# A change to a kernel

A Trainium2 kernel in Tile for eight cores. Each change is traced through the code before it is run; then its result is given, and at the end why.

## The inputs

From the reference program:

~~~python
kernel_name = 'mk_xattn_ffn_d1_seqx_r8_0a059a'
~~~

The reference program's inputs, by name, type and shape, before any split over the cores:

~~~text
x: bfloat16 [4, 256, 256]
ctx_1024: bfloat16 [4, 256, 128]
L0_xattn_in_proj_w: bfloat16 [256, 128]
L0_xattn_conv_w: bfloat16 [256, 4]
L0_xattn_conv_b: bfloat16 [256]
L0_xattn_x_proj_w: bfloat16 [40, 256]
L0_xattn_dt_proj_w: bfloat16 [256, 8]
L0_xattn_dt_proj_b: bfloat16 [256]
L0_xattn_A_log: bfloat16 [256, 16]
L0_xattn_D: bfloat16 [256]
L0_ffn_Wg: bfloat16 [256, 8]
L0_ffn_w1: bfloat16 [8, 256, 1024]
L0_ffn_w2: bfloat16 [8, 1024, 256]
~~~

## The kernel

This version passes the check below. Lines that stand in the diff are not repeated here, as marked.

~~~python
from concourse import mybir
import concourse.bass as bass
ALU = mybir.AluOpType
ACT = mybir.ActivationFunctionType
ENG = mybir.EngineType
BF = mybir.dt.bfloat16
F32 = mybir.dt.float32
RG = [list(range(8))]
AX = mybir.AxisListType.X
def input_shard_spec():
    batch = ("core_a", "core_b")
    return {
        "x": (batch, None, None),
        "ctx_1024": (batch, None, None),
        "L0_xattn_dt_proj_w": ("hbm", None),
        "L0_xattn_dt_proj_b": ("hbm",),
        "L0_xattn_A_log": ("hbm", None),
        "L0_xattn_D": ("hbm",),
        "L0_ffn_w1": (("core_a", "core_b", "hbm"), None, None),
# ... lines 20 to 39 stand in the diff
    ones = sb.tile([128, 256], BF, name="ones")
    V.memset(ones[:], 1.0)
    P.affine_select(out=ident[:], in_=ones[:, 0:128], compare_op=ALU.is_equal, fill=0.0, base=0, pattern=[[-1, 128]], channel_multiplier=1)
    ctx_sb = sb.tile([128, 2, 128], BF, name="ctx_sb")
    nc.sync.dma_start(out=ctx_sb[:], in_=ctx[0].rearrange("(t p) d -> p t d", p=128))
    ip = sb.tile([128, 2, 128], BF, name="ip")
# ... lines 46 to 164 stand in the diff
    pbc = ps.tile([128, 2, 256], F32, name="pbc", tag="bc", bufs=3)
    for j in range(2):
        for t in range(2):
            T.matmul(pbc[:, j, :], xpr[:, t, j].rearrange("p a n -> p (a n)"), u[:, t, :], start=(t == 0), stop=(t == 1))
    dtbf = sb.tile([128, 1], F32, name="dtbf")
    V.tensor_copy(dtbf[:], dtb[:])
    vb = sb.tile([128, 256], F32, name="vb")
    dl = sb.tile([128, 256], BF, name="dl")
# ... lines 173 to 325 stand in the diff
        for b in range(4):
# ... lines 327 to 341 stand in the diff
        cum = sb.tile([128, 4 * NCH], F32, name="cum")
        V.tensor_tensor_scan(cum[:], onesf[:], mflat, 0.0, ALU.mult, ALU.add)
        mb = sb.tile([128, 4 * NCH], BF, name="mb")
        V.tensor_copy(mb[:], mflat)
        cb2 = sb.tile([128, 4 * NCH], BF, name="cb2")
        V.tensor_tensor(cb2[:], cum[:], mflat, op=ALU.subtract)
        pp = ps.tile([128, 4 * NCH], F32, name="pp", tag="y", bufs=1)
# ... lines 349 to 397 stand in the diff
    def block(i):
# ... lines 399 to 406 stand in the diff
            S.activation(dst, src, ACT.Copy, scale=gf[:, b, c:c + 1])
        else:
            V.tensor_scalar(dst, src, gf[:, b, c:c + 1], None, op0=ALU.mult)
    def total(i):
        c, bs = pieces[i]
        n = 32 * len(bs)
        pf = ps.tile([128, n], F32, name="pf", tag="y", bufs=1)
# ... lines 414 to 428 stand in the diff
    down(1, 0, po)
    capacity()
    for b in range(4):
        gate(0, b, ct[0][:, b, :], "V")
    send(0)
    down(1, 1, po)
    gate(1, 0, po[:, 0, :], "V")
    gate(1, 1, po[:, 1, :], "A")
    send(1)
    po = ps.tile([128, 2, 256], F32, name="po", tag="out", bufs=2)
    down(1, 2, po)
    total(0)
    down(1, 3, po)
    gate(1, 2, po[:, 0, :], "V")
    gate(1, 3, po[:, 1, :], "A")
    send(2)
    total(1)
    total(2)
~~~

## The check

Each version is built for the chip and then run in the instruction-level simulator with its race detector on. The run must end, and the outputs must be finite and agree with the reference within bounds. A version can fail by a data race, a semaphore race, a deadlock, NaN or inf, wrong values, a read of memory that it has not written, or a refusal by the build. The simulator fills memory that was never written with NaN and refuses most reads of bytes that still belong to an earlier tile. Tile gives a tile its slot at its first write; tiles of one tag take their slots in the order in which the code first writes them, while other ready work may be reordered; a deadlock over slots is found when the kernel is built. The race detector takes semaphore waits and drains, with what follows from them, as order. Queue order serves between TensorE's matmuls and transposes, except in the row-tile case below; on another engine it does not order a compute instruction's write after an earlier compute instruction's read, whatever the distance. It also counts as data races, when nothing orders them, two engines on one PSUM bank and 32-partition quadrant, reads included; two matmuls from different row tiles of one tiling mode into one bank and quadrant; and two Pool instructions in which different Q7 cores both read or both write the same 16 partitions, the cores being counted from each operand's start partition. A wait on an engine's compute instruction covers its earlier compute instructions. Most reads of SBUF or PSUM bytes last written under another tensor's name are refused, padding included.

## Change 1, to the kernel above

~~~diff
--- before.py
+++ after.py
@@ -20,20 +20,22 @@
         "L0_ffn_w2": (("core_a", "core_b", "hbm"), None, None),
     }
 NCH = 2
-LC = 256 // NCH
 CAP = 320.0
 EPS = 1e-5
+CHUNKS = [(0, 64, 8), (64, 64, 8), (128, 128, 4)]
+GROUPS = [(0, 0), (0, 8), (1, 0), (1, 8), (2, 0), (2, 4), (2, 8), (2, 12)]
 def kernel(tc, ins, outs):
     nc = tc.nc
     with tc.sbuf_pool(name="sb", bufs=1) as sb, tc.sbuf_pool(name="wk", bufs=2) as wk, tc.psum_pool(name="ps", bufs=1) as ps:
-        every = [sb.tile([128, 8, LC], BF, name=f"every{c}") for c in range(NCH)]
+        ev01 = sb.tile([128, 2, 8, 64], BF, name="ev01")
+        ev2 = sb.tile([128, 8, 128], BF, name="ev2")
         widths = [128, 64, 64]
         red = [sb.tile([128, 8, n], BF, name=f"red{i}") for i, n in enumerate(widths)]
         fin = [sb.tile([128, 8, n], BF, name=f"fin{i}") for i, n in enumerate(widths)]
-        with tc.collective(replica_groups=RG, shared_outs=[t[:] for t in every + red + fin], sems=NCH + 6) as cc:
+        with tc.collective(replica_groups=RG, shared_outs=[t[:] for t in [ev01, ev2] + red + fin], sems=9) as cc:
             with tc.manual_schedule(engines={ENG.PE, ENG.DVE, ENG.Activation, ENG.Pool, ENG.SP}):
-                body(tc, nc, ins, outs[0], sb, wk, ps, cc, every, red, fin)
-def body(tc, nc, ins, out, sb, wk, ps, cc, every, red, fin):
+                body(tc, nc, ins, outs[0], sb, wk, ps, cc, ev01, ev2, red, fin)
+def body(tc, nc, ins, out, sb, wk, ps, cc, ev01, ev2, red, fin):
     x, ctx = ins["x"], ins["ctx_1024"]
     V, S, T, P = nc.vector, nc.scalar, nc.tensor, nc.gpsimd
     ident = sb.tile([128, 128], BF, name="ident")
@@ -46,119 +48,128 @@
     nc.scalar.dma_start(out=ip[:], in_=ins["L0_xattn_in_proj_w"].rearrange("(t p) d -> p t d", p=128))
     cw = sb.tile([128, 2, 4], BF, name="cw")
     nc.scalar.dma_start(out=cw[:], in_=ins["L0_xattn_conv_w"].rearrange("(t p) k -> p t k", p=128))
-    hs_ = nc.sync.partition_id() % 2
-    xr = sb.tile([128, 256], BF, name="xr")
-    nc.sync.dma_start(out=xr[:], in_=x[0, bass.ds(hs_ * 128, 128), :])
+    al = sb.tile([128, 16], BF, name="al")
+    nc.sync.dma_start(out=al[:], in_=ins["L0_xattn_A_log"][:, :])
+    xf = sb.tile([128, 2, 256], BF, name="xf")
+    nc.sync.dma_start(out=xf[:], in_=x[0].rearrange("(t p) d -> p t d", p=128))
     xp = sb.tile([40, 256], BF, name="xp")
-    nc.scalar.dma_start(out=xp[:], in_=ins["L0_xattn_x_proj_w"][:, :])
+    nc.sync.dma_start(out=xp[:], in_=ins["L0_xattn_x_proj_w"][:, :])
     cb = sb.tile([128, 2], BF, name="cb")
     nc.sync.dma_start(out=cb[:], in_=ins["L0_xattn_conv_b"].rearrange("(t p) -> p t", p=128))
     dtw = sb.tile([128, 8], BF, name="dtw")
-    nc.scalar.dma_start(out=dtw[:], in_=ins["L0_xattn_dt_proj_w"][:, :])
+    nc.sync.dma_start(out=dtw[:], in_=ins["L0_xattn_dt_proj_w"][:, :])
     dtb = sb.tile([128, 1], BF, name="dtb")
     nc.sync.dma_start(out=dtb[:], in_=ins["L0_xattn_dt_proj_b"].rearrange("(p o) -> p o", o=1))
-    al = sb.tile([16, 128], BF, name="al")
-    nc.sync.dma_start(out=al[:], in_=ins["L0_xattn_A_log"].rearrange("(t a) n -> t (a n)", t=16))
+    w1 = sb.tile([128, 2, 1024], BF, name="w1")
+    nc.sync.dma_start(out=w1[:], in_=ins["L0_ffn_w1"][0].rearrange("(t p) f -> p t f", p=128))
     dv = sb.tile([128, 1], BF, name="dv")
     nc.sync.dma_start(out=dv[:], in_=ins["L0_xattn_D"].rearrange("(p o) -> p o", o=1))
-    xc = sb.tile([128, 2, 128], BF, name="xc")
-    nc.sync.dma_start(out=xc[:], in_=x[0].rearrange("(t p) d -> p t d", p=128)[:, :, bass.ds(hs_ * 128, 128)])
     wg = sb.tile([128, 2, 8], BF, name="wg")
     nc.sync.dma_start(out=wg[:], in_=ins["L0_ffn_Wg"].rearrange("(t p) k -> p t k", p=128))
-    w1 = sb.tile([128, 2, 1024], BF, name="w1")
-    nc.sync.dma_start(out=w1[:], in_=ins["L0_ffn_w1"][0].rearrange("(t p) f -> p t f", p=128))
     w2 = sb.tile([128, 8, 256], BF, name="w2")
     nc.sync.dma_start(out=w2[:], in_=ins["L0_ffn_w2"][0].rearrange("(t p) d -> p t d", p=128))
+    S.preload_act_table_set("natural_log_exp_and_others")
+    an = sb.tile([128, 16], BF, name="an")
+    S.activation(an[:], al[:], ACT.Exp)
     S.preload_act_table_set("silu_and_others")
     wps = ps.tile([128, 256], F32, name="wps", tag="y", bufs=1)
     def keep_busy(n):
         for _ in range(n):
             T.matmul(wps[:], ones[:, 0:128], ones[:], start=True, stop=True)
     pidt = nc.tensor.partition_id()
-    keep_busy(8)
-    sel = sb.tile([128, 2048], BF, name="sel")
+    keep_busy(4)
+    pid = nc.vector.partition_id()
+    cwf = sb.tile([128, 8], F32, name="cwf")
+    dg = sb.tile([128, 8, 128], BF, name="dg")
+    cen = sb.tile([128, 128], BF, name="cen")
+    V.memset(cen[:], 1.0 / 256)
+    ncen = sb.tile([128, 128], BF, name="ncen")
+    V.memset(ncen[:], -1.0 / 256)
+    xin = sb.tile([128, 2, 4 + 256], BF, name="xin")
+    V.memset(xin[:, :, 0:4], 0.0)
+    wgx = sb.tile([128, 2, 9], BF, name="wgx")
+    V.memset(wgx[:], 1.0 / 256)
+    onesf = sb.tile([128, 4 * NCH], F32, name="onesf")
+    V.memset(onesf[:], 1.0)
     zb = sb.tile([128, 248], BF, name="zb")
     P.memset(zb[:], 1.0)
     P.affine_select(out=zb[:], in_=zb[:], compare_op=ALU.is_ge, fill=0.0, base=1920, pattern=[[-16, 248]], channel_multiplier=1)
     P.affine_select(out=zb[:], in_=zb[:], compare_op=ALU.is_ge, fill=0.0, base=15 - 1920, pattern=[[16, 248]], channel_multiplier=-1)
     ust = sb.tile([128, 128], BF, name="ust")
     P.affine_select(out=ust[:], in_=ones[:, 0:128], compare_op=ALU.is_gt, fill=0.0, base=0, pattern=[[1, 128]], channel_multiplier=-1)
-    pid = nc.vector.partition_id()
-    cen = sb.tile([128, 128], BF, name="cen")
-    V.memset(cen[:], 1.0 / 256)
-    ncen = sb.tile([128, 128], BF, name="ncen")
-    V.memset(ncen[:], -1.0 / 256)
-    cT = sb.tile([128, 256], BF, name="cT")
-    xin = sb.tile([128, 2, 4 + 256], BF, name="xin")
-    V.memset(xin[:, :, 0:4], 0.0)
-    wgx = sb.tile([128, 2, 9], BF, name="wgx")
-    V.memset(wgx[:], 1.0 / 256)
-    onesf = sb.tile([128, 4 * NCH], F32, name="onesf")
-    V.memset(onesf[:], 1.0)
-    epsc = sb.tile([128, 1], F32, name="epsc")
-    V.memset(epsc[:], EPS)
-    W = LC + 2
-    dA = [sb.tile([128, 16, W], F32, name=f"dA{c}") for c in range(NCH)]
-    db = [sb.tile([128, 16, W], F32, name=f"db{c}") for c in range(NCH)]
-    hh = [sb.tile([128, 16, W], BF, name=f"hh{c}") for c in range(NCH)]
-    V.tensor_copy(sel[:].rearrange("p (e n) -> p e n", n=16), ident[:].unsqueeze(2).broadcast_to([128, 128, 16]))
+    dA, db, hh = [], [], []
+    for s, (_, w, _) in enumerate(CHUNKS):
+        dA.append(sb.tile([128, 16, w + 2], F32, name=f"dA{s}"))
+        db.append(sb.tile([128, 16, w + 2], BF, name=f"db{s}"))
+        hh.append(sb.tile([128, 16, w + 2], BF, name=f"hh{s}"))
+        P.memset(dA[s][:, :, 0:2], 0.0)
+        P.memset(db[s][:, :, 0:2], 0.0)
+    sel = sb.tile([128, 128, 16], BF, name="sel")
+    selA = sb.tile([128, 128, 16], BF, name="selA")
+    idw = ident[:].unsqueeze(2).broadcast_to([128, 128, 16])
     idc = sb.tile([128, 128], BF, name="idc")
     V.tensor_tensor(idc[:], ident[:], cen[:], op=ALU.subtract)
     pt = ps.tile([128, 256], BF, name="pt", tag="pre", bufs=2)
     for t in range(2):
         T.transpose(pt[:, t * 128:(t + 1) * 128], ctx_sb[:, t, :], ident[:])
-    keep_busy(1)
+    cT = sb.tile([128, 256], BF, name="cT")
     V.tensor_copy(cT[:], pt[:])
     pip = ps.tile([128, 256], BF, name="pip", tag="pre", bufs=2)
     for t in range(2):
         T.transpose(pip[:, t * 128:(t + 1) * 128], ip[:, t, :], ident[:])
+    V.tensor_copy(cwf[:], cw[:].rearrange("p t k -> p (t k)"))
     ipT = sb.tile([128, 256], BF, name="ipT")
     V.tensor_copy(ipT[:], pip[:])
-    cwf = sb.tile([128, 8], F32, name="cwf")
-    V.tensor_copy(cwf[:], cw[:].rearrange("p t k -> p (t k)"))
-    dg = sb.tile([128, 8, 128], BF, name="dg")
-    keep_busy(2)
+    keep_busy(1)
     pxi = [ps.tile([128, 256], F32, name=f"pxi{t}", tag="bc", bufs=3) for t in range(2)]
     for t in range(2):
         T.matmul(pxi[t][:], ipT[:, t * 128:(t + 1) * 128], cT[:], start=True, stop=True)
-    px = ps.tile([128, 2, 40], BF, name="px", tag="pre", bufs=2)
-    for t in range(2):
-        T.transpose(px[:, t, :], xp[:, t * 128:(t + 1) * 128], ident[0:40, 0:40])
     for i in range(4):
         V.tensor_scalar(dg[:, i, :], ident[:], cwf[:, i:i + 1], None, op0=ALU.mult)
+    S.copy(xin[:, 1, 4:], pxi[1][:])
+    V.tensor_copy(xin[:, 0, 4:], pxi[0][:])
     for i in range(4, 8):
-        P.tensor_scalar(dg[:, i, :], ident[:], cwf[:, i:i + 1], None, op0=ALU.mult)
-    for c in range(NCH):
-        P.memset(dA[c][:, :, 0:2], 0.0)
-        P.memset(db[c][:, :, 0:2], 0.0)
-    S.copy(xin[:, 0, 4:], pxi[0][:])
-    S.copy(xin[:, 1, 4:], pxi[1][:])
+        V.tensor_scalar(dg[:, i, :], ident[:], cwf[:, i:i + 1], None, op0=ALU.mult)
+    px = ps.tile([128, 2, 40], BF, name="px", tag="pre", bufs=2)
+    for t in range(2):
+        T.transpose(px[:, t, :], xp[:, t * 128:(t + 1) * 128], ident[0:40, 0:40])
     pd = ps.tile([8, 128], BF, name="pd", tag="pre", bufs=2)
     T.transpose(pd[:], dtw[:], ident[:])
-    xpr = sb.tile([128, 2, 2, 8, 16], BF, name="xpr")
+    xr = sb.tile([128, 256], BF, name="xr")
+    V.tensor_copy(xr[:].unsqueeze(1), xf[:, bass.ds(pid % 2, 1), :])
+    st = sb.tile([128, 6], F32, name="st")
+    V.bn_stats(st[:], xr[:])
+    mv = sb.tile([128, 2], F32, name="mv")
+    V.bn_aggr(mv[:], st[:])
+    zr = sb.tile([128, 1], F32, name="zr")
+    zm = sb.tile([128, 1], F32, name="zm")
+    P.tensor_scalar(zr[:], mv[:, 1:2], EPS, -0.5, op0=ALU.add, op1=ALU.pow)
     dtT = sb.tile([8, 128], BF, name="dtT")
     V.tensor_copy(dtT[:], pd[:])
-    for t in range(2):
-        V.tensor_copy(xpr[:, t], px[:, t, 8:40].rearrange("p (j n) -> p j n", j=2).unsqueeze(2).broadcast_to([128, 2, 8, 16]))
     pu = [ps.tile([128, 256], F32, name=f"pu{t}", tag="out", bufs=2) for t in range(2)]
     u = sb.tile([128, 2, 256], BF, name="u")
     wdt = sb.tile([128, 2, 128], BF, name="wdt")
+    sz = sb.tile([128, 256], F32, name="sz")
+    xpr = sb.tile([128, 2, 2, 8, 16], BF, name="xpr")
+    pdt = ps.tile([128, 2, 128], F32, name="pdt", tag="bc", bufs=3)
     for t in range(2):
         for k in range(4):
             T.matmul(pu[t][:], dg[:, t * 4 + k, :], xin[:, t, k + 1:k + 257], start=(k == 0), stop=(k == 3))
         S.activation(u[:, t, :], pu[t][:], ACT.Silu, bias=cb[:, t:t + 1])
         if t == 0:
-            pdt = ps.tile([128, 2, 128], F32, name="pdt", tag="bc", bufs=3)
             for t_ in range(2):
                 T.matmul(pdt[:, t_, :], xp[0:8, t_ * 128:(t_ + 1) * 128], dtT[:], start=True, stop=True)
-            V.tensor_copy(wdt[:], pdt[:])
+    V.scalar_tensor_tensor(zm[:], mv[:, 0:1], -1.0, zr[:], op0=ALU.mult, op1=ALU.mult)
+    for t in range(2):
+        V.tensor_copy(xpr[:, t], px[:, t, 8:40].rearrange("p (j n) -> p j n", j=2).unsqueeze(2).broadcast_to([128, 2, 8, 16]))
+    V.tensor_copy(wdt[:], pdt[:])
+    S.activation(sz[:], xr[:], ACT.Silu, scale=zr[:], bias=zm[:])
     S.preload_act_table_set("natural_log_exp_and_others")
-    st = sb.tile([128, 6], F32, name="st")
-    V.bn_stats(st[:], xr[:])
-    mv = sb.tile([128, 2], F32, name="mv")
-    V.bn_aggr(mv[:], st[:])
-    pa = ps.tile([128, 16], BF, name="pa", tag="pre", bufs=2)
-    T.transpose(pa[:], al[:], ident[0:16, 0:16])
+    V.tensor_tensor(selA[:], idw, an[:].unsqueeze(1).broadcast_to([128, 128, 16]), op=ALU.mult)
+    pxt = ps.tile([128, 256], BF, name="pxt", tag="pre", bufs=2)
+    for t in range(2):
+        T.transpose(pxt[:, t * 128:(t + 1) * 128], xf[:, t, bass.ds((pidt % 2) * 128, 128)], ident[:])
+    xT = sb.tile([128, 256], BF, name="xT")
     pdl = ps.tile([128, 256], F32, name="pdl", tag="out", bufs=2)
     for t in range(2):
         T.matmul(pdl[:], wdt[:, t, :], u[:, t, :], start=(t == 0), stop=(t == 1))
@@ -173,153 +184,140 @@
     du = sb.tile([128, 256], BF, name="du")
     uo = sb.tile([128, 256], BF, name="uo")
     bc = sb.tile([128, 2, 256], BF, name="bc")
-    an = sb.tile([128, 16], F32, name="an")
-    def cols(c):
-        return slice(c * LC, (c + 1) * LC)
-    def delta_a(c):
-        V.tensor_scalar(vb[:, cols(c)], pdl[:, cols(c)], dtbf[:], 30.0, op0=ALU.add, op1=ALU.min)
-        S.activation(vb[:, cols(c)], vb[:, cols(c)], ACT.Exp)
-        S.activation(vb[:, cols(c)], vb[:, cols(c)], ACT.Ln, bias=1.0)
-    def delta_b(c):
-        V.scalar_tensor_tensor(dl[:, cols(c)], pdl[:, cols(c)], dtbf[:], vb[:, cols(c)], op0=ALU.add, op1=ALU.max)
-        V.tensor_tensor(du[:, cols(c)], dl[:, cols(c)], uo[:, cols(c)], op=ALU.mult)
-    S.activation(an[:], pa[:], ACT.Exp)
-    delta_a(0)
+    def half(c):
+        return slice(c * 128, (c + 1) * 128)
+    def delta_v(c):
+        V.tensor_scalar(vb[:, half(c)], pdl[:, half(c)], dtbf[:], 30.0, op0=ALU.add, op1=ALU.min)
+    def delta_s(c):
+        S.activation(vb[:, half(c)], vb[:, half(c)], ACT.Exp)
+        S.activation(vb[:, half(c)], vb[:, half(c)], ACT.Ln, bias=1.0)
+    def delta_u(c):
+        V.scalar_tensor_tensor(dl[:, half(c)], pdl[:, half(c)], dtbf[:], vb[:, half(c)], op0=ALU.add, op1=ALU.max)
+        V.tensor_tensor(du[:, half(c)], dl[:, half(c)], uo[:, half(c)], op=ALU.mult)
+    delta_v(0)
+    delta_s(0)
+    V.tensor_copy(uo[:].unsqueeze(1), u[:, bass.ds(pid % 2, 1), :])
+    V.tensor_copy(bc[:, 0, :], pbc[:, 0, :])
+    V.tensor_copy(sel[:], idw)
     keep_busy(2)
-    V.tensor_copy(uo[:].unsqueeze(1), u[:, bass.ds(pid % 2, 1), :])
-    V.tensor_scalar(an[:], an[:], -1.0, None, op0=ALU.mult)
-    V.tensor_copy(bc[:, 0, :], pbc[:, 0, :])
-    delta_b(0)
-    x2 = [sb.tile([128, LC], BF, name=f"x2_{c}") for c in range(NCH)]
-    pys = {}
-    hcs = {}
-    def bcast_dA(c, g):
-        pdb = ps.tile([128, 4, LC], F32, name="pdb", tag="bc", bufs=3)
-        for t in range(4 * g, 4 * g + 4):
-            T.matmul(pdb[:, t - 4 * g, :], sel[:, t * 128:(t + 1) * 128], dl[:, cols(c)], start=True, stop=True)
-        for t in range(4 * g, 4 * g + 4):
-            S.activation(dA[c][:, t, 2:], pdb[:, t - 4 * g, :], ACT.Exp, scale=an[:, t:t + 1])
-    def bcast_du(c, g):
-        pdu = ps.tile([128, 4, LC], F32, name="pdu", tag="bc", bufs=3)
-        for t in range(4 * g, 4 * g + 4):
-            T.matmul(pdu[:, t - 4 * g, :], sel[:, t * 128:(t + 1) * 128], du[:, cols(c)], start=True, stop=True)
-        return pdu
-    def scan_group(c, g, pdu):
-        s = slice(4 * g, 4 * g + 4)
-        if c:
-            V.tensor_copy(db[c][:, s, 1:2], hh[c - 1][:, s, W - 1:W])
-        V.tensor_tensor(db[c][:, s, 2:], pdu[:], bc[:, 0, cols(c)].unsqueeze(1).broadcast_to([128, 4, LC]), op=ALU.mult)
-        V.tensor_tensor_scan(hh[c][:, s, :].rearrange("p t l -> p (t l)"), dA[c][:, s, :].rearrange("p t l -> p (t l)"), db[c][:, s, :].rearrange("p t l -> p (t l)"), 0.0, ALU.mult, ALU.add)
-        hc = wk.tile([128, 4, LC], BF, name="hc", bufs=3)
-        eng = P if g < 3 else V
-        eng.tensor_tensor(hc[:], hh[c][:, s, 2:], bc[:, 1, cols(c)].unsqueeze(1).broadcast_to([128, 4, LC]), op=ALU.mult)
-        hcs[c, g] = hc
-    def y_group(c, g):
-        if g == 0:
-            py = ps.tile([128, LC], F32, name="py", tag="y", bufs=1)
-            pys[c] = py
-            T.matmul(py[:], dd[:], uo[:, cols(c)], start=True, stop=False)
-        for t in range(4 * g, 4 * g + 4):
-            T.matmul(pys[c][:], zb[:, 120 - 8 * t:248 - 8 * t], hcs[c, g][:, t - 4 * g, :], start=False, stop=(t == 15))
-    def finish_x2(c):
-        ym = wk.tile([128, LC], F32, name="ym")
-        V.tensor_tensor(ym[:], pys[c][:], sz[:, cols(c)], op=ALU.mult)
-        V.tensor_tensor(x2[c][:], ym[:], xT[:, cols(c)], op=ALU.add)
-        inc = cc.remote_dma_broadcast_einops(every[c][:], x2[c][:], remote_sem=cc.sems[c], repeat="R p f -> S p R f")
-        cc.wait_inc(cc.sems[c], inc, acquire=[every[c][:]])
+    delta_u(0)
+    dd = sb.tile([128, 128], BF, name="dd")
+    dvf = sb.tile([128, 1], F32, name="dvf")
+    x2 = [sb.tile([128, 128], BF, name=f"x2_{c}") for c in range(NCH)]
+    pys, hcs, pdus = {}, {}, {}
+    def gr(g):
+        s, t0 = GROUPS[g]
+        l0, w, nt = CHUNKS[s]
+        return s, t0, nt, l0, w
+    def bc_dA(g):
+        s, t0, nt, l0, w = gr(g)
+        pdb = ps.tile([128, nt, w], F32, name="pdb", tag="bc", bufs=3)
+        for t in range(t0, t0 + nt):
+            T.matmul(pdb[:, t - t0, :], selA[:, t * 8:(t + 1) * 8, :].rearrange("p e n -> p (e n)"), dl[:, l0:l0 + w], start=True, stop=True)
+        return pdb
+    def ex_dA(g, pdb):
+        s, t0, nt, l0, w = gr(g)
+        S.activation(dA[s][:, t0:t0 + nt, 2:], pdb[:], ACT.Exp, scale=-1.0)
+    def bc_du(g):
+        s, t0, nt, l0, w = gr(g)
+        pdu = ps.tile([128, nt, w], F32, name="pdu", tag="bc", bufs=3)
+        for t in range(t0, t0 + nt):
+            T.matmul(pdu[:, t - t0, :], sel[:, t * 8:(t + 1) * 8, :].rearrange("p e n -> p (e n)"), du[:, l0:l0 + w], start=True, stop=True)
+        pdus[g] = pdu
+    def ev_du(g):
+        s, t0, nt, l0, w = gr(g)
+        d = wk.tile([128, nt, w], BF, name="dub", bufs=3)
+        S.copy(d[:], pdus[g][:])
+        pdus[g] = d
+    def bm(g):
+        s, t0, nt, l0, w = gr(g)
+        V.tensor_tensor(db[s][:, t0:t0 + nt, 2:], pdus[g][:], bc[:, 0, l0:l0 + w].unsqueeze(1).broadcast_to([128, nt, w]), op=ALU.mult)
+    def scan(g):
+        s, t0, nt, l0, w = gr(g)
+        r = slice(t0, t0 + nt)
+        if s:
+            wp = CHUNKS[s - 1][1] + 2
+            V.tensor_copy(db[s][:, r, 1:2], hh[s - 1][:, r, wp - 1:wp])
+        V.tensor_tensor_scan(hh[s][:, r, :].rearrange("p t l -> p (t l)"), dA[s][:, r, :].rearrange("p t l -> p (t l)"), db[s][:, r, :].rearrange("p t l -> p (t l)"), 0.0, ALU.mult, ALU.add)
+    def cm(g, eng):
+        s, t0, nt, l0, w = gr(g)
+        hc = wk.tile([128, nt, w], BF, name="hc", bufs=3)
+        eng.tensor_tensor(hc[:], hh[s][:, t0:t0 + nt, 2:], bc[:, 1, l0:l0 + w].unsqueeze(1).broadcast_to([128, nt, w]), op=ALU.mult)
+        hcs[g] = hc
+    def ysum(g):
+        s, t0, nt, l0, w = gr(g)
+        if t0 == 0:
+            pys[s] = ps.tile([128, w], F32, name="py", tag="y", bufs=1)
+            T.matmul(pys[s][:], dd[:], uo[:, l0:l0 + w], start=True, stop=False)
+        for t in range(t0, t0 + nt):
+            T.matmul(pys[s][:], zb[:, 120 - 8 * t:248 - 8 * t], hcs[g][:, t - t0, :], start=False, stop=(t == 15))
+    every = [ev01[:, 0], ev01[:, 1], ev2[:]]
+    def finish_x2(s):
+        l0, w, _ = CHUNKS[s]
+        xs = x2[l0 // 128][:, l0 % 128:l0 % 128 + w]
+        ym = wk.tile([128, w], F32, name="ym")
+        V.tensor_tensor(ym[:], pys[s][:], sz[:, l0:l0 + w], op=ALU.mult)
+        V.tensor_tensor(xs, ym[:], xT[:, l0:l0 + w], op=ALU.add)
+        inc = cc.remote_dma_broadcast_einops(every[s], xs, remote_sem=cc.sems[s], repeat="R p f -> S p R f")
+        cc.wait_inc(cc.sems[s], inc, acquire=[every[s]])
     w1c = sb.tile([128, 2, 1024], BF, name="w1c")
     def center(t, q):
         pc = ps.tile([128, 512], F32, name="pc", tag="pre", bufs=2)
         T.matmul(pc[:], idc[:], w1[:, t, q * 512:(q + 1) * 512], start=True, stop=False)
         T.matmul(pc[:], ncen[:], w1[:, 1 - t, q * 512:(q + 1) * 512], start=False, stop=True)
         S.copy(w1c[:, t, q * 512:(q + 1) * 512], pc[:])
-    dd = sb.tile([128, 128], BF, name="dd")
-    dvf = sb.tile([128, 1], F32, name="dvf")
-    xT = sb.tile([128, 256], BF, name="xT")
-    zr = sb.tile([128, 1], F32, name="zr")
-    zm = sb.tile([128, 1], F32, name="zm")
-    zn = sb.tile([128, 256], F32, name="zn")
-    sz = sb.tile([128, 256], F32, name="sz")
-    for g in range(4):
-        bcast_dA(0, g)
-        pdu = bcast_du(0, g)
-        if g == 0:
-            V.tensor_copy(bc[:, 1, :], pbc[:, 1, :])
-            V.tensor_copy(dvf[:], dv[:])
-            V.tensor_scalar(dd[:], ident[:], dvf[:], None, op0=ALU.mult)
+    hs = [sb.tile([128, 8, 4, 128], BF, name=f"hs{c}") for c in range(NCH)]
+    ct = [sb.tile([128, 4, 256], BF, name=f"ct{c}") for c in range(NCH)]
+    def rhs(s, t):
+        return every[s].rearrange("p (b t) l -> p t b l", t=2)[:, t]
+    def relu(dst, src, eng):
+        if eng == "A":
+            S.activation(dst, src, ACT.Relu)
         else:
-            y_group(0, g - 1)
-        scan_group(0, g, pdu)
-        if g == 0:
-            S.activation(zr[:], mv[:, 1:2], ACT.Ln, bias=epsc[:])
-            S.activation(zr[:], zr[:], ACT.Exp, scale=-0.5)
-            V.scalar_tensor_tensor(zm[:], mv[:, 0:1], -1.0, zr[:], op0=ALU.mult, op1=ALU.mult)
-        if g == 1:
-            P.tensor_scalar(zn[:], xr[:], zr[:], zm[:], op0=ALU.mult, op1=ALU.add)
-            S.activation(sz[:], zn[:], ACT.Exp, scale=-1.0)
-            S.activation(sz[:], sz[:], ACT.Ln, bias=1.0)
-            S.activation(sz[:], sz[:], ACT.Exp, scale=-1.0)
-            P.tensor_tensor(sz[:], sz[:], zn[:], op=ALU.mult)
-            pxt = ps.tile([128, 256], BF, name="pxt", tag="pre", bufs=2)
+            V.tensor_scalar(dst, src, 0.0, None, op0=ALU.max)
+    def up01(s, fp, eng="A"):
+        ph = ps.tile([128, 2, 4, 64], F32, name="ph", tag="pre", bufs=2)
+        for j in range(2):
+            f = 2 * fp + j
             for t in range(2):
-                T.transpose(pxt[:, t * 128:(t + 1) * 128], xc[:, t, :], ident[:])
-            S.copy(xT[:], pxt[:])
-        if g == 2:
-            delta_a(1)
-            delta_b(1)
-    center(0, 0)
-    center(1, 0)
-    y_group(0, 3)
-    finish_x2(0)
-    center(0, 1)
-    center(1, 1)
-    pg = ps.tile([128, 2, 8], F32, name="pg", tag="pre", bufs=2)
-    for t in range(2):
-        T.matmul(pg[:, t, :], idc[:], wg[:, t, :], start=True, stop=False)
-        T.matmul(pg[:, t, :], ncen[:], wg[:, 1 - t, :], start=False, stop=True)
-    S.copy(wgx[:, :, 0:8], pg[:])
-    hs = [sb.tile([128, 8, 4 * LC], BF, name=f"hs{c}") for c in range(NCH)]
-    ct = [sb.tile([128, 4, 256], BF, name=f"ct{c}") for c in range(NCH)]
-    def up(c, f, eng):
-        ph = ps.tile([128, 4, LC], F32, name="ph", tag="pre", bufs=2)
+                T.matmul(ph[:, j], w1c[:, t, f * 128:(f + 1) * 128], rhs(s, t), start=(t == 0), stop=(t == 1))
+        relu(hs[0][:, 2 * fp:2 * fp + 2, :, s * 64:(s + 1) * 64], ph[:], eng)
+    def up2(f, eng="A"):
+        ph = ps.tile([128, 4, 128], F32, name="ph", tag="pre", bufs=2)
         for t in range(2):
-            T.matmul(ph[:], w1c[:, t, f * 128:(f + 1) * 128], every[c][:].rearrange("p (b t) l -> p t b l", t=2)[:, t], start=(t == 0), stop=(t == 1))
-        src = ph[:].rearrange("p b l -> p (b l)")
-        if eng == "A":
-            S.activation(hs[c][:, f, :], src, ACT.Relu)
-        else:
-            V.tensor_scalar(hs[c][:, f, :], src, 0.0, None, op0=ALU.max)
+            T.matmul(ph[:], w1c[:, t, f * 128:(f + 1) * 128], rhs(2, t), start=(t == 0), stop=(t == 1))
+        relu(hs[1][:, f], ph[:], eng)
     def down(c, b, po):
         for f in range(8):
-            T.matmul(po[:, b % 2, :], hs[c][:, f, b * LC:(b + 1) * LC], w2[:, f, :], start=(f == 0), stop=(f == 7))
+            T.matmul(po[:, b % 2, :], hs[c][:, f, b, :], w2[:, f, :], start=(f == 0), stop=(f == 7))
     maskall = sb.tile([128, 4, NCH], F32, name="maskall")
     gall = sb.tile([128, 4, NCH], F32, name="gall")
-    sqs = {}
-    def square(c, eng):
-        sq = wk.tile([128, 8, LC], BF, name="sq")
-        if eng is S:
-            S.activation(sq[:], every[c][:], ACT.Square)
-        else:
-            eng.tensor_tensor(sq[:], every[c][:], every[c][:], op=ALU.mult)
-        sqs[c] = sq
-    def route_mm(c):
+    sq01 = sb.tile([128, 2, 8, 64], BF, name="sq01")
+    sq2 = sb.tile([128, 8, 128], BF, name="sq2")
+    def tokens(c, r):
+        return ev01[:, :, r, :] if c == 0 else ev2[:, r, :]
+    def tokens_sq(c, r):
+        return sq01[:, :, r, :] if c == 0 else sq2[:, r, :]
+    def route(c):
         pr = ps.tile([128, 4, 10], F32, name="pr", tag="y", bufs=1)
         for b in range(4):
             for t in range(2):
-                T.matmul(pr[:, b, 0:9], every[c][:, 2 * b + t, :], wgx[:, t, :], start=(t == 0), stop=(t == 1))
+                T.matmul(pr[:, b, 0:9], tokens(c, 2 * b + t), wgx[:, t, :], start=(t == 0), stop=(t == 1))
             for t in range(2):
-                T.matmul(pr[:, b, 9:10], sqs[c][:, 2 * b + t, :], cen[:, 0:1], start=(t == 0), stop=(t == 1))
+                T.matmul(pr[:, b, 9:10], tokens_sq(c, 2 * b + t), cen[:, 0:1], start=(t == 0), stop=(t == 1))
+        yield
         rt = wk.tile([128, 4, 10], F32, name="rt")
         V.tensor_copy(rt[:], pr[:])
-        return rt
-    def route(c, rt):
         var = wk.tile([128, 4, 1], F32, name="var")
         V.tensor_tensor(var[:], rt[:, :, 8:9], rt[:, :, 8:9], op=ALU.mult)
         V.tensor_tensor(var[:], rt[:, :, 9:10], var[:], op=ALU.subtract)
         V.tensor_scalar(var[:], var[:], 0.0, EPS, op0=ALU.max, op1=ALU.add)
+        yield
         rstd = wk.tile([128, 4, 1], F32, name="rstd")
         S.activation(rstd[:], var[:], ACT.Ln)
+        yield
         S.activation(rstd[:], rstd[:], ACT.Exp, scale=-0.5)
+        yield
         lg = wk.tile([128, 4, 8], F32, name="lg")
         V.tensor_tensor(lg[:], rt[:, :, 0:8], rstd[:].broadcast_to([128, 4, 8]), op=ALU.mult)
         mx = wk.tile([128, 4, 8], F32, name="mx")
@@ -327,15 +325,18 @@
             V.max(mx[:, b, :], lg[:, b, :])
         ex = wk.tile([128, 4, 8], F32, name="ex")
         V.tensor_tensor(ex[:], lg[:], mx[:, :, 0:1].broadcast_to([128, 4, 8]), op=ALU.subtract)
+        V.tensor_tensor(maskall[:, :, c:c + 1], lg[:, :, bass.ds(pid, 1)], mx[:, :, 1:2], op=ALU.is_ge)
+        yield
         S.activation(ex[:], ex[:], ACT.Exp)
-        V.tensor_tensor(maskall[:, :, c:c + 1], lg[:, :, bass.ds(pid, 1)], mx[:, :, 1:2], op=ALU.is_ge)
+        yield
         sm = wk.tile([128, 4], F32, name="sm")
         V.tensor_reduce(sm[:], ex[:], AX, ALU.add)
+        g1 = wk.tile([128, 4, 1], F32, name="g1")
+        V.tensor_tensor(g1[:], ex[:, :, bass.ds(pid, 1)], rstd[:], op=ALU.mult)
         V.reciprocal(sm[:], sm[:])
-        g1 = wk.tile([128, 4, 1], F32, name="g1")
-        V.tensor_tensor(g1[:], ex[:, :, bass.ds(pid, 1)], sm[:].unsqueeze(2), op=ALU.mult)
-        V.tensor_tensor(g1[:], g1[:], rstd[:], op=ALU.mult)
-        V.tensor_tensor(gall[:, :, c:c + 1], g1[:], maskall[:, :, c:c + 1], op=ALU.mult)
+        V.tensor_tensor(g1[:], g1[:], maskall[:, :, c:c + 1], op=ALU.mult)
+        V.tensor_tensor(gall[:, :, c:c + 1], g1[:], sm[:].unsqueeze(2), op=ALU.mult)
+        yield
     gf = sb.tile([128, 4, NCH], F32, name="gf")
     def capacity():
         mflat = maskall[:].rearrange("p b c -> p (b c)")
@@ -349,49 +350,126 @@
         T.matmul(pp[:], ust[:], mb[:], start=True, stop=False)
         T.matmul(pp[:], ones[:, 0:128], cb2[:], start=False, stop=True)
         V.scalar_tensor_tensor(gf[:].rearrange("p b c -> p (b c)"), pp[:], CAP, gall[:].rearrange("p b c -> p (b c)"), op0=ALU.is_lt, op1=ALU.mult)
-    bcast_dA(1, 0)
-    pd0 = bcast_du(1, 0)
-    scan_group(1, 0, pd0)
-    bcast_dA(1, 1)
-    pd1 = bcast_du(1, 1)
-    scan_group(1, 1, pd1)
-    for f in range(3):
-        up(0, f, "A")
-    y_group(1, 0)
-    bcast_dA(1, 2)
-    pd2 = bcast_du(1, 2)
-    scan_group(1, 2, pd2)
-    for f in range(3, 6):
-        up(0, f, "A")
-    bcast_dA(1, 3)
-    pd3 = bcast_du(1, 3)
-    y_group(1, 1)
-    scan_group(1, 3, pd3)
-    for f in range(6, 8):
-        up(0, f, "A")
+    b0 = bc_dA(0)
+    ex_dA(0, b0)
+    bc_du(0)
+    b1 = bc_dA(1)
+    ex_dA(1, b1)
+    bm(0)
+    V.tensor_copy(bc[:, 1, :], pbc[:, 1, :])
+    bc_du(1)
+    bm(1)
+    b2 = bc_dA(2)
+    ex_dA(2, b2)
+    scan(0)
+    bc_du(2)
+    V.tensor_copy(dvf[:], dv[:])
+    V.tensor_scalar(dd[:], ident[:], dvf[:], None, op0=ALU.mult)
+    V.tensor_copy(xT[:], pxt[:])
+    center(0, 0)
+    cm(0, P)
+    scan(1)
+    b3 = bc_dA(3)
+    ex_dA(3, b3)
+    center(1, 0)
+    ysum(0)
+    cm(1, V)
+    bm(2)
+    center(0, 1)
+    ysum(1)
+    finish_x2(0)
+    center(1, 1)
+    bc_du(3)
+    pg = ps.tile([128, 2, 8], F32, name="pg", tag="pre", bufs=2)
+    for t in range(2):
+        T.matmul(pg[:, t, :], idc[:], wg[:, t, :], start=True, stop=False)
+        T.matmul(pg[:, t, :], ncen[:], wg[:, 1 - t, :], start=False, stop=True)
+    S.copy(wgx[:, :, 0:8], pg[:])
+    delta_v(1)
+    delta_s(1)
+    scan(2)
+    cm(2, P)
+    delta_u(1)
+    bm(3)
+    scan(3)
+    up01(0, 0)
+    b4 = bc_dA(4)
+    ex_dA(4, b4)
+    bc_du(4)
+    up01(0, 1)
+    up01(0, 2)
+    ysum(2)
+    bc5 = bc_dA(5)
+    cm(3, V)
+    bm(4)
+    up01(0, 3)
+    ex_dA(5, bc5)
+    ysum(3)
+    finish_x2(1)
+    P.tensor_tensor(sq01[:, 0], ev01[:, 0], ev01[:, 0], op=ALU.mult)
+    scan(4)
+    cm(4, P)
+    bc_du(5)
+    ev_du(5)
+    bm(5)
+    scan(5)
+    P.tensor_tensor(sq01[:, 1], ev01[:, 1], ev01[:, 1], op=ALU.mult)
+    b6 = bc_dA(6)
+    ex_dA(6, b6)
+    bc_du(6)
+    ev_du(6)
+    bm(6)
+    cm(5, P)
+    up01(1, 0)
+    up01(1, 1)
+    r0 = route(0)
+    next(r0)
+    b7 = bc_dA(7)
+    ex_dA(7, b7)
+    bc_du(7)
+    scan(6)
+    cm(6, P)
+    next(r0)
+    next(r0)
+    ysum(4)
+    up01(1, 2)
+    next(r0)
+    bm(7)
+    scan(7)
+    up01(1, 3)
+    ysum(5)
     po = ps.tile([128, 2, 256], F32, name="po", tag="out", bufs=2)
     down(0, 0, po)
-    y_group(1, 2)
+    ysum(6)
+    cm(7, V)
     down(0, 1, po)
     S.copy(ct[0][:, 0:2, :], po[:])
-    y_group(1, 3)
-    finish_x2(1)
-    square(0, P)
+    next(r0)
+    next(r0)
+    ysum(7)
+    finish_x2(2)
     po = ps.tile([128, 2, 256], F32, name="po", tag="out", bufs=2)
     down(0, 2, po)
     down(0, 3, po)
     S.copy(ct[0][:, 2:4, :], po[:])
-    up(1, 0, "A")
-    square(1, V)
-    rt0 = route_mm(0)
-    up(1, 1, "A")
-    route(0, rt0)
-    up(1, 2, "A")
-    rt1 = route_mm(1)
-    up(1, 3, "A")
-    route(1, rt1)
-    for f in range(4, 8):
-        up(1, f, "A")
+    next(r0)
+    V.tensor_tensor(sq2[:], ev2[:], ev2[:], op=ALU.mult)
+    up2(0)
+    up2(1)
+    r1 = route(1)
+    next(r1)
+    next(r1)
+    up2(2)
+    next(r1)
+    up2(3)
+    next(r1)
+    up2(4)
+    next(r1)
+    up2(5)
+    next(r1)
+    up2(6)
+    next(r1)
+    up2(7)
     cs = [sb.tile([128, 8, 128], BF, name=f"cs{c}") for c in range(NCH)]
     NQ = 3
     pieces = [(0, [0, 1, 2, 3]), (1, [0, 1]), (1, [2, 3])]
@@ -399,8 +477,8 @@
         c, bs = pieces[i]
         return cs[c][:, 2 * bs[0]:2 * bs[-1] + 2, :].rearrange("p a d -> p (a d)").rearrange("p (s f) -> p s f", s=8)
     def send(i):
-        inc = cc.remote_dma_broadcast_einops(red[i][:], block(i), remote_sem=cc.sems[NCH + i], rearrange="R p S f -> S p R f")
-        cc.wait_inc(cc.sems[NCH + i], inc, acquire=[red[i][:]])
+        inc = cc.remote_dma_broadcast_einops(red[i][:], block(i), remote_sem=cc.sems[3 + i], rearrange="R p S f -> S p R f")
+        cc.wait_inc(cc.sems[3 + i], inc, acquire=[red[i][:]])
     def gate(c, b, src, eng):
         dst = cs[c][:, 2 * b:2 * b + 2, :].rearrange("p a d -> p (a d)")
         if eng == "A":
@@ -414,15 +492,15 @@
         if len(bs) == 4:
             T.matmul(pf[:], x2[c][:], ident[:], start=True, stop=False)
         else:
-            T.matmul(pf[:], every[c][:, bass.ds(pidt // 2 + 2 * bs[0], 1), :].rearrange("p o l -> p (o l)"), ident[:, bass.ds((pidt % 2) * n, n)], start=True, stop=False)
+            T.matmul(pf[:], ev2[:, bass.ds(pidt // 2 + 2 * bs[0], 1), :].rearrange("p o l -> p (o l)"), ident[:, bass.ds((pidt % 2) * n, n)], start=True, stop=False)
         for r in range(8):
             T.matmul(pf[:], ident[:], red[i][:, r, :], start=False, stop=(r == 7))
         fo = sb.tile([128, n], BF, name=f"fo{i}")
         V.tensor_copy(fo[:], pf[:])
-        inc = cc.remote_dma_broadcast_einops(fin[i][:], fo[:], remote_sem=cc.sems[NCH + NQ + i], repeat="R p f -> S p R f")
-        cc.wait_inc(cc.sems[NCH + NQ + i], inc, acquire=[fin[i][:]])
+        inc = cc.remote_dma_broadcast_einops(fin[i][:], fo[:], remote_sem=cc.sems[3 + NQ + i], repeat="R p f -> S p R f")
+        cc.wait_inc(cc.sems[3 + NQ + i], inc, acquire=[fin[i][:]])
         nc.sync.dma_start(
-            out=out[bs[0]:bs[-1] + 1, c * LC:(c + 1) * LC, :].rearrange("b l d -> l b d"),
+            out=out[bs[0]:bs[-1] + 1, c * 128:(c + 1) * 128, :].rearrange("b l d -> l b d"),
             in_=fin[i][:].rearrange("p r f -> p (r f)").rearrange("p (b d) -> p b d", d=256),
         )
     po = ps.tile([128, 2, 256], F32, name="po", tag="out", bufs=2)
~~~

### Trace

1. The diff, hunk by hunk.
 - Header: `every0/1` become `ev01` [128,2,8,64] and `ev2` [128,8,128]; `sems=9`; `CHUNKS` (64, 64, 128) and `GROUPS` (eight) are new.
 - Setup: `al` is [128,16], `xf` replaces `xr`/`xc` loads, `an` is an early Exp, memsets move, `db` becomes BF, `selA` is new, `dg` moves to DVE, `zr` is a Pool `pow`, `sz` one Silu, `pxt` moves up.
 - Scan: helpers `bc_dA` through `ysum` on tags "bc", "hc", "dub", "y"; `finish_x2` takes three chunks.
 - FFN and route: `up01`, `up2`, `tokens`, generator `route`; then the new issue list.
 - Tail: semaphore indices 3+i and 3+NQ+i; `ev2` in `total`.

2. Semaphores. `finish_x2` uses 0, 1, 2; `send` uses 3, 4, 5; `total` uses 3+3+i = 6, 7, 8. Nine are declared, and each has one broadcast and one `wait_inc`. No index is shared.

3. Does the decay keep its value? `selA[p,e,n]` is ident[p,e]·an[p,n]. For tile t, the stationary columns (e n) of `selA[:, t*8:(t+1)*8, :]` give row e·16+n = exp(A_log)[8t+e,n]·dl[8t+e]. `ex_dA` takes exp with scale -1.0. The old code had the same product, with `an` in the scale operand; only a bf16 rounding of `an` is new. `sel` slices cover 8·16 = 128 columns at t=0, and columns of e 120..127 at t=15. The layout agrees.

4. Scan and carry. Widths w+2 are 66, 66, 130. Pool zeroes columns 0 and 1 of every `dA` and `db`. At s=1, g=2, `db[1][:, 0:8, 1:2]` takes `hh[0][:, 0:8, 65:66]`, written by scan(0). At s=2, g=4, rows 0:4 take `hh[1]` column 65 from scan(2); g=7, rows 12:16, takes scan(3). With dA zero at columns 0 and 1 the state restarts, then takes the carry. Every scanned byte has a writer.

5. Can tag "bc" (three banks) lock? First writes: pxi0, pxi1, pdt, pbc, b0, pdu0, b1, pdu1, b2, pdu2, b3, pdu3, and so on. At b1, pbc and pdu0 are live; b0 is freed by `ex_dA(0)`. Even if b1 took pbc's slot, DVE runs `bm(0)` and then the copy of `pbc[:, 1, :]`, neither needing b1. b3 can take pdu1's slot after `bm(1)`; b4 pdu2's after `bm(2)`; bc5 pdu3's after `bm(3)`; each release is written earlier. `ev_du(5)` and `ev_du(6)` free their banks on ACT. No cycle forms.

6. Tag "y" (one bank): wps, py0, py1, pr, py2, pr, pp, pf. The last `keep_busy(2)` precedes ysum(0). py0's last read is in `finish_x2(0)`, before ysum(2). pr of route(0) is written by the first `next(r0)` after `finish_x2(1)`, and copied to `rt` by the second, before ysum(4) opens py2. `finish_x2(2)` precedes route(1). The order holds.

7. Tags "pre" and "out". px follows pt (freed by the `cT` copy), pd follows pip (`ipT`), pxt follows pd (`dtT`), and center(1,0) comes after the `xT` copy. "out": pdl follows pu0; the first po takes pu1's slot; the second needs pdl, last read in `delta_u(1)`, far earlier. Banks total 1+2+3+2 = 8.

8. "hc", three slots: cm(3) needs ysum(0), cm(4) ysum(1), cm(5) ysum(2), cm(6) ysum(3), cm(7) ysum(4). Each ysum is written before its cm. "dub" has two users in three slots.

9. Are generators finished? `route` yields seven times, and `gall` is written before the seventh. r0 gets 1, 2, 1, 2, 1 = 7 nexts; r1 gets 2 and then one after each of up2(2) to up2(6) = 7. `maskall` and `gall` are full before `capacity()`.

10. Who writes `ev01` before its reads? Chunk s lands at `ev01[:, s]` from x2[0] columns s·64. `up01(0, ...)` reads only slot 0 after semaphore 0's acquire; `sq01[:, 0]` and `sq01[:, 1]` are squared by Pool, SBUF to SBUF, and the second and `up01(1, ...)` come after `finish_x2(1)`. All cores send before they wait, so no cross-core cycle arises. `hs[0]` columns s·64 are filled by fp 0..3 for s=0 and s=1 before down(0,0). Two groups in one `ph` bank run one after another: j=1's start clears bits only once j=0 is complete. The Trainium skill's PSUM page says it clears bits, not data, so j=0 stays.

11. Is `tokens(0, r)` = `ev01[:, :, r, :]` legal as stationary operand? It is [128,2,64]: partition from dim 0, a free step of 512 elements, 128 columns, matching `pr`'s 128 partitions. The SBUF page of the Trainium skill gives each later dim an element step along the partition; this stays inside the row. Token order is 0..63 then 64..127, matching `x2[0]` and `hs[0]`. Any builder refusal is unseen here.

12. Setup operands. `zr` on Pool reads SBUF `mv`; the Trainium skill does not say whether Pool takes `pow`, and nothing printed forbids it. (var+EPS)^-0.5 equals the old Ln/Exp form. `zm` = -mean·zr is on DVE before the Silu. Silu runs before the second `natural_log` preload, and `an`'s Exp after the first. `xr` is `xf[:, pid%2, :]`, the same rows; the transposes of `xf` at (pidt%2)·128 match old `xc`. Dynamic operands on TensorE appear in `total` too, with `pidt`.

13. Engine cycle in setup? PE's pu[0] needs `dg` and `xin[:, 0]`; DVE's copy needs pxi[0], earlier on PE. ACT's Silu `sz` needs `zm`, which needs Pool's `zr`, which needs `mv`, all earlier in code. `dd`, `sel`, `dl` half 0 and `bc[:, 1]` are written before ysum(0), bc_du(0), bc_dA(0) and cm(0). Removed names (`LC`, `W`, `epsc`, `zn`, `sqs`) are not used in printed lines.

14. Weighing. No slot cycle, missing writer, shared semaphore or wrong index was found. The riskiest new access is the split stationary read `ev01[:, :, r, :]`; both halves are covered by the acquires of semaphores 0 and 1 before `route(0)`. A refusal over that operand or over Pool `pow` stays possible but unsupported. The forecast is a pass.

Verdict before the run: it passes the check (chance of passing: 75 in 100).

### Result

The version was refused by the build.

~~~text
AssertionError: tensor_scalar on nc.gpsimd: op0=add and op1=pow must each be one of bypass, add, subtract, mult, max, min, is_equal, is_gt, is_ge, is_le, is_lt, the Pool engine's TENSOR_SCALAR op set (neuron-cc: NCC_IXCG966 "Instruction engine check failed (Pool)"; a bit-vector op pair is a Vector-engine-only form there, NCC_IBIR766). not_equal and the bit-vector ops run on nc.vector.tensor_scalar; divide, pow, mod and abs_max on neither engine's tensor_scalar
~~~

## Trying a fix

The message refuses a `tensor_scalar` on `nc.gpsimd` with `op0=add`, `op1=pow`: `pow` is outside Pool's set, and neither engine's `tensor_scalar` takes it. The only printed line with that pair is the added `P.tensor_scalar(zr[:], mv[:, 1:2], EPS, -0.5, op0=ALU.add, op1=ALU.pow)`. Moving it to `V` would meet the same limit. No other printed line uses `pow`, `divide`, `mod` or `abs_max`. A repair has to supply (var+EPS)^-0.5 before `zm` and the Silu of `sz`. An add on DVE, then `Ln` and `Exp` with scale -0.5 on ACT, gives it, as `route` does for `rstd`. Both functions are in `natural_log_exp_and_others`, already loaded for `an`. The preload of `silu_and_others` therefore belongs after them; only `S.copy`, whose function every set holds, lies between `an` and this place.

~~~diff
--- before.py
+++ after.py
@@ -72,5 +72,4 @@
     an = sb.tile([128, 16], BF, name="an")
     S.activation(an[:], al[:], ACT.Exp)
-    S.preload_act_table_set("silu_and_others")
     wps = ps.tile([128, 256], F32, name="wps", tag="y", bufs=1)
     def keep_busy(n):
@@ -144,5 +143,8 @@
     zr = sb.tile([128, 1], F32, name="zr")
     zm = sb.tile([128, 1], F32, name="zm")
-    P.tensor_scalar(zr[:], mv[:, 1:2], EPS, -0.5, op0=ALU.add, op1=ALU.pow)
+    V.tensor_scalar(zr[:], mv[:, 1:2], EPS, None, op0=ALU.add)
+    S.activation(zr[:], zr[:], ACT.Ln)
+    S.activation(zr[:], zr[:], ACT.Exp, scale=-0.5)
+    S.preload_act_table_set("silu_and_others")
     dtT = sb.tile([8, 128], BF, name="dtT")
     V.tensor_copy(dtT[:], pd[:])
~~~

Every operator left is one that the kernel already uses on that engine. `mv` is complete on DVE before ACT needs `zr`, and DVE waits for `zr` only at `zm`, so the new ACT wait closes no cycle. The Silu preload still precedes the first Silu of `u`. No tile or semaphore is added. The main risk is a second fault hidden by this early refusal, in the split `ev01` accesses or the new slot order. Chance of passing: 70 in 100.

The patched version was refused by the build.

~~~text
AssertionError: matmul: the stationary operand (lhsT) lowers to [[1024, 128], [512, 2], [1, 64]], which must be a [K, M] pattern with exactly one free dimension (got 3 dims including the partition dim); slice or rearrange lhsT so its free dims merge (the compiler back end: "RHS AP can only have one free dimension")
~~~

### A second try, on top of the first

The `pow` refusal is gone, and a second fault that it hid now shows; the first cause was right. `ev01` is [128, 2, 8, 64], so a partition row has 1024 elements and one slot 8·64 = 512. `tokens(0, r)` returns `ev01[:, :, r, :]`, the [512, 2], [1, 64] of the message: two free dimensions that cannot merge, where a stationary operand may have one. Step 11 judged this operand legal. The change's `tokens_sq` has the same slip in `sq01[:, :, r, :]`. This repair puts each block's 128 tokens side by side. `sq01` can be written so by Pool; the tokens get such a copy too. Rearranging `ev01` itself would interleave the two broadcast destinations, while a copy keeps each landing area contiguous with its own acquire.

~~~diff
--- before.py
+++ after.py
@@ -295,10 +295,11 @@
     maskall = sb.tile([128, 4, NCH], F32, name="maskall")
     gall = sb.tile([128, 4, NCH], F32, name="gall")
-    sq01 = sb.tile([128, 2, 8, 64], BF, name="sq01")
+    sq01 = sb.tile([128, 8, 128], BF, name="sq01")
+    tk01 = sb.tile([128, 8, 128], BF, name="tk01")
     sq2 = sb.tile([128, 8, 128], BF, name="sq2")
     def tokens(c, r):
-        return ev01[:, :, r, :] if c == 0 else ev2[:, r, :]
+        return tk01[:, r, :] if c == 0 else ev2[:, r, :]
     def tokens_sq(c, r):
-        return sq01[:, :, r, :] if c == 0 else sq2[:, r, :]
+        return sq01[:, r, :] if c == 0 else sq2[:, r, :]
     def route(c):
         pr = ps.tile([128, 4, 10], F32, name="pr", tag="y", bufs=1)
@@ -409,5 +410,6 @@
     ysum(3)
     finish_x2(1)
-    P.tensor_tensor(sq01[:, 0], ev01[:, 0], ev01[:, 0], op=ALU.mult)
+    P.tensor_copy(tk01[:, :, 0:64], ev01[:, 0])
+    P.tensor_tensor(sq01[:, :, 0:64], ev01[:, 0], ev01[:, 0], op=ALU.mult)
     scan(4)
     cm(4, P)
@@ -416,5 +418,6 @@
     bm(5)
     scan(5)
-    P.tensor_tensor(sq01[:, 1], ev01[:, 1], ev01[:, 1], op=ALU.mult)
+    P.tensor_copy(tk01[:, :, 64:128], ev01[:, 1])
+    P.tensor_tensor(sq01[:, :, 64:128], ev01[:, 1], ev01[:, 1], op=ALU.mult)
     b6 = bc_dA(6)
     ex_dA(6, b6)
~~~

Each `tokens` and `tokens_sq` slice becomes 128 adjacent elements in token order 0 to 127, matching `x2[0]` and `hs[0]`. Both halves are written before `route(0)` is issued, and the Pool copies wait on the same semaphores as the squares, so no new wait cycle arises. `tk01` adds 128·8·2 = 2048 bytes per partition. A race or lock that the build never reached may still show, which is the main risk. Chance of passing: 72 in 100.

The patched version passed the check.

The run confirms that both refusals are gone and that the build then hid no third fault; the patched version was not run on a chip. The patch cures both faults. It gives up the early preload of the Silu set and Pool's computation of `zr`, and adds `tk01` and two Pool copies. Neither the later preload nor the choice to copy rather than lay out `ev01` anew was tested alone.

## Why change 1 failed

Two rules decide the case, both taken from the build's messages: an op must belong to the set of its engine and instruction form, and a stationary operand may have one free dimension after merging. Before the change, `S.activation(zr[:], mv[:, 1:2], ACT.Ln, bias=epsc[:])` and an Exp with `scale=-0.5` kept the inverse root on ScalarE. The stationary slice `every[c][:, 2 * b + t, :]` was one run of 128 elements, and `sqs[c]` had the same form.

On a chip. The build refuses this version, so no program exists and nothing reaches a chip.

The trace in hindsight. Step 12 reached the right line and the right doubt, then took "nothing printed forbids it" as permission. Step 14 again called a refusal over Pool `pow` "possible but unsupported". The exact op list is printed nowhere before the message. Still, no other printed line uses `ALU.pow`, and the printed Pool `tensor_scalar` calls of the kernel before the change use mult and add.

Step 11 went wrong as well. It checked the partition, the step and the token order of `ev01[:, :, r, :]`, but not how many free dimensions a stationary operand may have. The second run refused it. The warning sign was there: apart from `sq01[:, :, r, :]`, which has the same form, the other printed stationary operands are single runs, or merge into one, as the `selA` slices do; only moving operands such as `rhs(s, t)` keep two free dimensions.

Both doubts were named, so 75 in 100 was too high for two forms without a precedent in the printed code. The semaphore indices of step 2 and the generator counts of step 9 hold.

To carry over. When a change moves arithmetic to another instruction form or splits a tile, check two things: that each op is in the op set of that engine and form (pow is in neither engine's `tensor_scalar`), and that each stationary operand still merges into one free dimension.
